# A change to a kernel

A Trainium2 kernel in raw Bass. Each change is traced through the code before it is run; then its result is given, and at the end why.

## The inputs

The reference program's inputs, by name, type and shape:

~~~text
x: float32 [16, 128, 128]
fside_BxSxS_0: float32 [16, 128, 128]
itok_B_0_5: int32 [16]
itok_B_0_2: int32 [16]
itok_B_0_7: int32 [16]
L0_cond_braak_embed: float32 [6, 128]
L0_attn_Wq: float32 [128, 128]
L0_attn_Wk: float32 [128, 128]
L0_attn_Wv: float32 [128, 128]
L0_attn_Wo: float32 [128, 128]
L0_cond2_Wi0: float32 [5, 128, 512]
L0_cond2_Wi1: float32 [5, 128, 512]
L0_cond2_Wo: float32 [5, 512, 128]
L0_cond2_sWi0: float32 [128, 512]
L0_cond2_sWi1: float32 [128, 512]
L0_cond2_sWo: float32 [512, 128]
L0_cond2_g0: float32 [256, 128]
L0_cond2_g1: float32 [128, 2]
L0_ffn_Wg: float32 [128, 8]
L0_ffn_bg: float32 [8]
L0_ffn_We: float32 [8, 128, 128]
L0_ffn_be: float32 [8, 128]
L1_cond_W1: float32 [128, 32]
L1_cond_b1: float32 [32]
L1_cond_v: float32 [32]
L1_attn_Wq: float32 [128, 128]
L1_attn_Wk: float32 [128, 128]
L1_attn_Wv: float32 [128, 256]
L1_attn_Wg: float32 [128, 256]
L1_attn_Wo: float32 [256, 128]
L1_attn_gn_weight: float32 [64]
L1_cond2_weight: float32 [8, 128, 128]
L1_cond2_bias: float32 [8, 128]
L1_ffn_w1: float32 [512, 128]
L1_ffn_b1: float32 [512]
L1_ffn_w2: float32 [128, 512]
L1_ffn_b2: float32 [128]
~~~

## The kernel

This version passes the check below. Parts that the changes do not touch are left out, as marked.

~~~python
from contextlib import ExitStack
import concourse.bass as bass
from concourse import mybir
F32 = mybir.dt.float32
BF16 = mybir.dt.bfloat16
F16 = mybir.dt.float16
FP8 = mybir.dt.float8e4
I32 = mybir.dt.int32
ALU = mybir.AluOpType
ACT = mybir.ActivationFunctionType
AX = mybir.AxisListType.X
P = 128
B = 16
NEG = -1.0e30
H0, DH0 = 16, 8
HQ = 4
QUARTERS = H0 // HQ
E0, FF = 5, 512
FC = FF // P
NE = 8
A1 = 32
H1, DV1 = 4, 64
VD = H1 * DV1
PAIR = 2
PAIRS = B // PAIR
def ge(eng, sem, count):
    if isinstance(count, int) and count <= 0:
        return
    eng.wait_ge(sem, count)
def apart(eng, passed):
    eng.sem_inc(passed, 1)
def row(t):
    return slice(t, t + 1) if isinstance(t, int) else bass.ds(t, 1)
def steps(eng, lag, step, ahead=0, count=B):
    head = (lag + 3) // 2 * 2
    last = (count - ahead) // 2 * 2
    for t in range(head):
        step(t, t % 2, t // 2)
    with eng.Fori(head // 2, last // 2) as k:
        step(2 * k, 0, k)
        step(2 * k + 1, 1, k)
    for t in range(last, count + lag):
        step(t, t % 2, t // 2)
def live(t, lag, count=B):
    return not isinstance(t, int) or 0 <= t - lag < count
def layer0_attention(nc, D, on, mask_loads):
    sb, sem, bank, xx, ident, idx, load = on.sb, on.sem, on.bank, on.xx, on.ident, on.idx, on.load
    emb = sb("emb", [P, 6, P])
    kt = sb("kt", [P, B, P])
    vs = sb("vs", [P, 2, P])
    wqk = sb("wqk", [P, 4, P])
    wv = sb("wv", [P, P])
    wo = sb("wo", [P, P])
    rope0 = sb("rope0", [P, 4, P])
    own = sb("own", [P, HQ])
    identb = sb("identb", [P, P], BF16)
    causalf = sb("causalf", [P, P])
    causal = sb("causal", [P, HQ, P], BF16)
    qts = sb("qts", [P, 2, P])
    nmc = sb("nmc", [P, 2])
    pc = sb("pc", [P, 2, P])
    sumc = sb("sumc", [P, 2])
    rc = sb("rc", [P, 2])
    pn = sb("pn", [P, 2, P])
    pts = sb("pts", [P, 2, P])
    yts = sb("yts", [P, 2, P])
    rtmp = sb("rtmp", [P, 4, P])
    qkr = sb("qkr", [P, 2, 2, P])
    kbd = sb("kbd", [P, 2, HQ, P])
    vz = sb("vz", [P, 2, H0, 32])
    nmh = sb("nmh", [P, 2, HQ])
    ph = sb("ph", [P, 2, HQ, P])
    pth = sb("pth", [P, 2, HQ, P])
    sumh = sb("sumh", [P, 2, H0])
    rh = sb("rh", [P, H0, DH0])
    rhs_ = sb("rhs", [P, H0])
    rbt = sb("rbt", [P, P])
    aot = sb("aot", [P, P])
    s_idx, s_ident, s_x, s_emb, s_wqk, s_wvo, s_rope0, s_small0 = (sem(n) for n in (
        "s_idx", "s_ident", "s_x", "s_emb", "s_wqk", "s_wvo", "s_rope0", "s_small0"))
    s_in = [sem("s_in_first"), sem("s_in_rest")]
    s_vs = [sem("s_vs0"), sem("s_vs1")]
    (a_bf, a_zero, a_qt, a_s, a_max, a_exp, a_rec, a_pn, a_ptp, a_pt, a_ytp, a_yt, a_qk, a_vp, a_v, a_rt, a_rope, a_kbd,
     a_hs, a_hm, a_he, a_ht, a_hev_d, a_hev_a, a_pv, a_rs, a_rh, a_rbp, a_rb, a_aot, a_ow, a_x) = (sem(n) for n in (
         "a_bf", "a_zero", "a_qt", "a_s", "a_max", "a_exp", "a_rec", "a_pn", "a_ptp", "a_pt", "a_ytp", "a_yt", "a_qk",
         "a_vp", "a_v", "a_rt", "a_rope", "a_kbd", "a_hs", "a_hm", "a_he", "a_ht", "a_hev_d", "a_hev_a", "a_pv", "a_rs",
         "a_rh", "a_rbp", "a_rb", "a_aot", "a_ow", "a_x"))
    FIRST = 4
    with nc.Block() as block:
        @block.sync
        def _(sp):
            sp.dma_start(idx[:, :, :], D["idx"]).then_inc(s_idx, 16)
            sp.dma_start(emb[:, :, :], D["emb"]).then_inc(s_emb, 16)
            sp.dma_start(xx[:, 1, 0:FIRST], D["xt"][:, 0:FIRST]).then_inc(s_in[0], 16)
            sp.dma_start(kt[:, 0:FIRST], D["kt"][:, 0:FIRST]).then_inc(s_in[0], 16)
            def step(t, p, k):
                ge(sp, a_ytp, t - 1)
                sp.dma_start(vs[:, p, :], D["v"][row(t)].rearrange("o t d -> (o t) d")).then_inc(s_vs[p], 16)
                if isinstance(t, int) and t == 1:
                    sp.dma_start(xx[:, 1, FIRST:B], D["xt"][:, FIRST:B]).then_inc(s_in[1], 16)
                    sp.dma_start(kt[:, FIRST:B], D["kt"][:, FIRST:B]).then_inc(s_in[1], 16)
                    sp.dma_start(xx[:, 0], D["x"]).then_inc(s_x, 16)
            steps(sp, 0, step)
            sp.wait_ge(s_idx, 16)
            mask_loads(sp)
        @block.gpsimd
        def _(pool):
            pool.memset(vz[:, :, :, :], 0.0).then_inc(a_zero, 1)
            pool.wait_ge(s_idx, 16)
            pool.wait_ge(s_emb, 16)
            pool.wait_ge(s_small0, 32)
            pool.wait_ge(s_in[0], 32)
            def step(t, p, k):
                if t == 3 if isinstance(t, int) else False:
                    pool.wait_ge(s_in[1], 32)
                if live(t, -1):
                    c, q = t + 1, 1 - p
                    stage = pool.value_load(idx[0:1, 0, row(c)], min_val=0, max_val=5)
                    ge(pool, a_s, c - 1)
                    apart(pool, on.passed_pool)
                    pool.tensor_tensor(qts[:, q, :], xx[:, 1, row(c), :].rearrange("p o s -> p (o s)"),
                                       emb[:, bass.ds(stage, 1), :].rearrange("p o s -> p (o s)"),
                                       ALU.add).then_inc(a_qt, 1)
                if live(t, 0):
                    ge(pool, a_rope, t + 1)
                    ge(pool, a_hs, 4 * (t - 1))
                    apart(pool, on.passed_pool)
                    for j in range(HQ):
                        ins = pool.tensor_scalar(kbd[:, p, j, :], qkr[:, p, 1, :], own[:, j:j + 1], 1.0, ALU.mult, ALU.mult)
                    ins.then_inc(a_kbd, 1)
            step(-1, 1, -1)
            steps(pool, 0, step, ahead=1)
        @block.tensor
        def _(pe):
            pe.wait_ge(s_in[0], 32)
            pe.wait_ge(s_ident, 16)
            pe.wait_ge(s_wqk, 16)
            pe.wait_ge(s_wvo, 32)
            pe.wait_ge(a_bf, 2)
            def scores(h, q, g):
                n = 4 * h + g
                b = bank[3 + g % 2]
                ge(pe, a_he, n - 1)
                if g == 0:
                    ge(pe, a_kbd, h + 1)
                pe.matmul(b, qkr[32 * g:32 * g + 32, q, 0, :], kbd[32 * g:32 * g + 32, q, :, :],
                          start=True, stop=False)
                pe.matmul(b, identb[:, :], causal[:, :, :], start=False, stop=True).then_inc(a_hs, 1)
            def turn(h, g):
                n = 4 * h + g
                b = bank[5 + g % 2]
                ge(pe, a_he, n + 1)
                ge(pe, a_hev_d if g % 2 == 0 else a_hev_a, 2 * h + g // 2)
                for j in range(HQ):
                    ins = pe.transpose(b[:, j * P:(j + 1) * P], ph[:, g % 2, j, :], ident[:, :])
                ins.then_inc(a_ht, 1)
            def weigh(h, q, g):
                ge(pe, a_hev_d if g % 2 == 0 else a_hev_a, 2 * h + g // 2 + 1)
                if g == 0:
                    ge(pe, a_v, h + 1)
                    ge(pe, a_aot, h)
                for j in range(HQ):
                    ins = pe.matmul(bank[7][32 * g:32 * g + 32, 0:P], vz[:, q, HQ * g + j, :], pth[:, g % 2, j, :],
                                    start=(j == 0), stop=(j == HQ - 1), tile_position=(0, 32 * g))
                ins.then_inc(a_pv, 1)
            def step(t, p, k):
                c, h, o = t, t - 1, t - 2
                q = 1 - p
                if isinstance(t, int) and t == 3:
                    pe.wait_ge(s_in[1], 32)
                if live(t, 1):
                    scores(h, q, 0)
                if live(t, 2):
                    turn(o, 3)
                    ge(pe, a_rh, o + 1)
                    ge(pe, a_x, o)
                    pe.transpose(bank[1][:, 0:P], rh[:, :, :].rearrange("p h d -> p (h d)"), ident[:, :]).then_inc(a_rbp, 1)
                    weigh(o, p, 2)
                if live(t, 0):
                    ge(pe, a_pt, c + 1)
                    ge(pe, s_vs[p], 16 * (k + 1))
                    pe.matmul(bank[0][:, 0:P], vs[:, p, :], pts[:, p, :], start=True, stop=True).then_inc(a_ytp, 1)
                if live(t, 1):
                    scores(h, q, 1)
                    turn(h, 0)
                if live(t, 2):
                    weigh(o, p, 3)
                if live(t, 0):
                    ge(pe, a_yt, c + 1)
                    ge(pe, a_rt, c)
                    for j in range(4):
                        ins = pe.matmul(bank[2][:, j * P:(j + 1) * P], wqk[:, j, :], yts[:, p, :], start=True, stop=True)
                    ins.then_inc(a_qk, 1)
                    pe.matmul(bank[0][:, 0:P], yts[:, p, :], wv[:, :], start=True, stop=True).then_inc(a_vp, 1)
                if live(t, 1):
                    scores(h, q, 2)
                    turn(h, 1)
                    weigh(h, q, 0)
                if live(t, -1):
                    ge(pe, a_qt, c + 2)
                    ge(pe, a_v, c + 1)
                    pe.matmul(bank[0][:, 0:P], qts[:, q, :], kt[:, row(c + 1), :], start=True, stop=True).then_inc(a_s, 1)
                if live(t, 1):
                    scores(h, q, 3)
                if live(t, 2):
                    ge(pe, a_aot, o + 1)
                    pe.matmul(bank[1][:, 0:P], aot[:, :], wo[:, :], start=True, stop=True)
                    pe.matmul(bank[1][:, P:2 * P], wo[:, :], aot[:, :], start=True, stop=True).then_inc(a_ow, 1)
                if live(t, 1):
                    turn(h, 2)
                    weigh(h, q, 1)
                if live(t, -1):
                    ge(pe, a_pn, c + 2)
                    pe.transpose(bank[0][:, 0:P], pn[:, q, :], ident[:, :]).then_inc(a_ptp, 1)
            step(-1, 1, -1)
            steps(pe, 2, step, ahead=1)
        @block.scalar
        def _(act):
            act.dma_start(ident[:, :], D["ident"]).then_inc(s_ident, 16)
            act.dma_start(wqk[:, :, :], D["wqk"]).then_inc(s_wqk, 16)
            act.dma_start(wv[:, :], D["wv"]).then_inc(s_wvo, 16)
            act.dma_start(wo[:, :], D["wo"]).then_inc(s_wvo, 16)
            act.dma_start(causalf[:, :], D["causal"]).then_inc(s_small0, 16)
            act.dma_start(own[:, :], D["own"]).then_inc(s_small0, 16)
            act.dma_start(rope0[:, :, :], D["rope0"]).then_inc(s_rope0, 16)
            act.wait_ge(a_zero, 1)
            def exps(h, q, g):
                ge(act, a_hm, 4 * h + g + 1)
                ge(act, a_ht, 4 * h + g - 1)
                if g == 0:
                    ge(act, a_rs, h - 1)
                for j in range(HQ):
                    ins = act.activation(ph[:, g % 2, j, :], bank[3 + g % 2][:, j * P:(j + 1) * P], ACT.Exp,
                                         bias=nmh[:, g % 2, j:j + 1], accum_out=sumh[:, q, HQ * g + j:HQ * g + j + 1])
                ins.then_inc(a_he, 1)
            def turned(h, g):
                ge(act, a_ht, 4 * h + g + 1)
                ge(act, a_pv, 4 * h + g - 1)
                act.activation(pth[:, g % 2, :, :], bank[5 + g % 2], ACT.Copy).then_inc(a_hev_a, 1)
            act.preload_act_table(ACT.Exp)
            def step(t, p, k):
                c, h, o = t, t - 1, t - 2
                q = 1 - p
                if isinstance(t, int) and t == 3:
                    load.start(act, "gated")
                    load.start(act, "mixture")
                if isinstance(t, int) and t == B - 1:
                    for group in ("pooling", "retention", "quantized"):
                        load.start(act, group)
                if live(t, 2):
                    turned(o, 3)
                if live(t, 1):
                    exps(h, q, 0)
                if live(t, 0):
                    ge(act, a_ytp, c + 1)
                    ge(act, a_vp, c - 1)
                    act.activation(yts[:, p, :], bank[0][:, 0:P], ACT.Copy).then_inc(a_yt, 1)
                if live(t, 2):
                    ge(act, a_rbp, o + 1)
                    ge(act, a_aot, o)
                    act.activation(rbt[:, :], bank[1][:, 0:P], ACT.Copy).then_inc(a_rb, 1)
                if live(t, 1):
                    exps(h, q, 1)
                if live(t, 0):
                    ge(act, a_vp, c + 1)
                    ge(act, a_pv, 4 * (c - 1))
                    for j in range(HQ):
                        ins = act.activation(vz[:, p, j:H0:HQ, DH0 * j:DH0 * (j + 1)],
                                             bank[0][:, 0:P].rearrange("p (g j d) -> p g j d", g=4, j=HQ)[:, :, j, :],
                                             ACT.Copy)
                    ins.then_inc(a_v, 1)
                if live(t, 1):
                    turned(h, 1)
                    exps(h, q, 2)
                if live(t, -1):
                    ge(act, a_max, c + 2)
                    ge(act, a_pn, c)
                    act.activation(pc[:, q, :], bank[0][:, 0:P], ACT.Exp, bias=nmc[:, q:q + 1],
                                   accum_out=sumc[:, q:q + 1]).then_inc(a_exp, 1)
                if live(t, 1):
                    exps(h, q, 3)
                if live(t, -1):
                    ge(act, a_ptp, c + 2)
                    ge(act, a_ytp, c)
                    act.activation(pts[:, q, :], bank[0][:, 0:P], ACT.Copy).then_inc(a_pt, 1)
            step(-1, 1, -1)
            steps(act, 2, step, ahead=1)
        @block.vector
        def _(dve):
            dve.wait_ge(s_ident, 16)
            dve.tensor_copy(identb[:, :], ident[:, :]).then_inc(a_bf, 1)
            dve.wait_ge(s_small0, 32)
            dve.tensor_copy(causal[:, :, :], causalf[:, :].unsqueeze(1).to_broadcast([P, HQ, P])).then_inc(a_bf, 1)
            dve.wait_ge(s_rope0, 16)
            def maxima(h, g):
                ge(dve, a_hs, 4 * h + g + 1)
                ge(dve, a_he, 4 * h + g - 1)
                dve.tensor_reduce(nmh[:, g % 2, :], bank[3 + g % 2].rearrange("p (h k) -> p h k", h=HQ), AX, ALU.max,
                                  negate=True).then_inc(a_hm, 1)
            def turned(h, g):
                ge(dve, a_ht, 4 * h + g + 1)
                ge(dve, a_pv, 4 * h + g - 1)
                dve.tensor_copy(pth[:, g % 2, :, :], bank[5 + g % 2]).then_inc(a_hev_d, 1)
            def step(t, p, k):
                c, h, o = t, t - 1, t - 2
                q = 1 - p
                if live(t, 2):
                    ge(dve, a_he, 4 * (o + 1))
                    dve.reciprocal(rhs_[:, :], sumh[:, p, :]).then_inc(a_rs, 1)
                    ge(dve, a_rs, o + 1)
                    ge(dve, a_rbp, o)
                    dve.tensor_copy(rh[:, :, :], rhs_[:, :].unsqueeze(2).to_broadcast([P, H0, DH0])).then_inc(a_rh, 1)
                if live(t, 1):
                    maxima(h, 0)
                    maxima(h, 1)
                    turned(h, 0)
                if live(t, 2):
                    ge(dve, a_pv, 4 * (o + 1))
                    ge(dve, a_rb, o + 1)
                    ge(dve, a_ow, o)
                    dve.tensor_tensor(aot[:, :], bank[7][:, 0:P], rbt[:, :], ALU.mult).then_inc(a_aot, 1)
                if live(t, 0):
                    ge(dve, a_qk, c + 1)
                    ge(dve, a_rope, c)
                    dve.tensor_tensor(rtmp[:, :, :], bank[2].rearrange("p (j s) -> p j s", j=4), rope0[:, :, :],
                                      ALU.mult).then_inc(a_rt, 1)
                    ge(dve, a_rt, c + 1)
                    ge(dve, a_hs, 4 * (c - 1))
                    ge(dve, a_kbd, c - 1)
                    dve.tensor_tensor(qkr[:, p, :, :], rtmp[:, 0:4:2, :], rtmp[:, 1:4:2, :], ALU.add).then_inc(a_rope, 1)
                if live(t, 1):
                    maxima(h, 2)
                if live(t, -1):
                    ge(dve, a_s, c + 2)
                    ge(dve, a_exp, c)
                    dve.tensor_reduce(nmc[:, q:q + 1], bank[0][:, 0:P], AX, ALU.max, negate=True).then_inc(a_max, 1)
                if live(t, 1):
                    maxima(h, 3)
                if live(t, -1):
                    ge(dve, a_exp, c + 2)
                    dve.reciprocal(rc[:, q:q + 1], sumc[:, q:q + 1]).then_inc(a_rec, 1)
                    ge(dve, a_rec, c + 2)
                    ge(dve, a_ptp, c)
                    dve.tensor_scalar(pn[:, q, :], pc[:, q, :], rc[:, q:q + 1], None, ALU.mult).then_inc(a_pn, 1)
                if live(t, 1):
                    turned(h, 2)
                if live(t, 2):
                    if isinstance(t, int) and t == 2:
                        dve.wait_ge(s_x, 16)
                    ge(dve, a_ow, o + 1)
                    both = xx[:, :, row(o), :]
                    dve.tensor_tensor(both, bank[1][:, 0:2 * P].rearrange("p (a n) -> p a n", a=2), both,
                                      ALU.add).then_inc(a_x, 1)
            step(-1, 1, -1)
            steps(dve, 2, step, ahead=1)
def layer0_gated_ffn(nc, D, on):
    sb, sem, bank, xx, idx, load = on.sb, on.sem, on.bank, on.xx, on.idx, on.load
    ewi = sb("ewi", [P, 2, 2, FF])
    ewo = sb("ewo", [P, 2, FC, P])
    gel = sb("gel", [P, 2, FF])
    hid = sb("hid", [P, 2, 2, FF])
    est = sb("est", [P, 2, B, P])
    hgate = sb("hgate", [P, B])
    lg = sb("lg", [P, 2, B])
    mg = sb("mg", [P, B])
    dg = sb("dg", [P, 2, B])
    eg = sb("eg", [P, 2, B])
    sg = sb("sg", [P, B])
    rg = sb("rg", [P, B])
    wg = sb("wgt", [P, 2, B])
    est1 = sb("est1", [P, B, P])
    s_ew = [sem("s_ew0"), sem("s_ew1")]
    b_up = [sem("b_up_e"), sem("b_up_s")]
    b_gel = [sem("b_gel_e"), sem("b_gel_s")]
    b_hid = [sem("b_hid_e"), sem("b_hid_s")]
    b_dn = [sem("b_dn_e"), sem("b_dn_s")]
    b_est, b_g, b_relu, b_l, b_lc, b_m, b_d, b_e, b_s, b_r, b_w, b_sh, b_c = (sem(n) for n in (
        "b_est", "b_g", "b_relu", "b_l", "b_lc", "b_m", "b_d", "b_e", "b_s", "b_r", "b_w", "b_sh", "b_c"))
    with nc.Block() as block:
        @block.sync
        def _(sp):
            def step(t, p, k):
                ge(sp, b_dn[0], t - 1)
                e = sp.value_load(idx[0:1, 1, row(t)], min_val=0, max_val=E0 - 1)
                sp.dma_start(ewi[:, p, 0, :], D["ewi0"][bass.ds(e, 1)].rearrange("o d f -> (o d) f")).then_inc(s_ew[p], 16)
                sp.dma_start(ewi[:, p, 1, :], D["ewi1"][bass.ds(e, 1)].rearrange("o d f -> (o d) f")).then_inc(s_ew[p], 16)
                sp.dma_start(ewo[:, p, :, :], D["ewo"][bass.ds(e, 1)].rearrange("o p c d -> (o p) c d")).then_inc(s_ew[p], 16)
            steps(sp, 0, step)
        @block.tensor
        def _(pe):
            load.wait(pe, "gated")
            def up(t, w, wi):
                ge(pe, b_hid[w], t)
                for j in range(2):
                    for c in range(FC):
                        ins = pe.matmul(bank[2 * w + j][:, c * P:(c + 1) * P], wi[:, j, c * P:(c + 1) * P],
                                        xx[:, 1, row(t), :], start=True, stop=True)
                ins.then_inc(b_up[w], 1)
            def down(t, p, w, w_out):
                ge(pe, b_hid[w], t + 1)
                for c in range(FC):
                    ins = pe.matmul(bank[4 + p][:, w * P:(w + 1) * P], w_out[:, c, :], hid[:, p, w, c * P:(c + 1) * P],
                                    start=(c == 0), stop=(c == FC - 1))
                ins.then_inc(b_dn[w], 1)
            def step(t, p, k):
                if live(t, 0):
                    up(t, 1, load["swi"])
                if live(t, 1):
                    ge(pe, b_est, t - 2)
                    down(t - 1, 1 - p, 0, ewo[:, 1 - p])
                if live(t, 0):
                    ge(pe, s_ew[p], 48 * (k + 1))
                    up(t, 0, ewi[:, p])
                if live(t, 1):
                    down(t - 1, 1 - p, 1, load["swo"])
            steps(pe, 1, step)
            pe.wait_ge(b_est, B)
            pe.matmul(bank[6][:, 0:B], load["g0"][:, 0, :], est[:, 0, :, 0], start=True, stop=False)
            pe.matmul(bank[6][:, 0:B], load["g0"][:, 1, :], est[:, 1, :, 0], start=False, stop=True).then_inc(b_g, 1)
            pe.wait_ge(b_relu, 1)
            pe.matmul(bank[7][:, 0:B], load["g1"][:, 0, :], hgate[:, :], start=True, stop=True)
            pe.matmul(bank[7][:, B:2 * B], load["g1"][:, 1, :], hgate[:, :], start=True, stop=True).then_inc(b_l, 1)
        @block.scalar
        def _(act):
            act.preload_act_table(ACT.Gelu_apprx_tanh)
            def step(t, p, k):
                for w, lag in ((1, 0), (0, 0)):
                    if live(t, lag):
                        ge(act, b_up[w], t + 1)
                        ge(act, b_hid[w], t)
                        act.activation(gel[:, w, :], bank[2 * w], ACT.Gelu_apprx_tanh).then_inc(b_gel[w], 1)
                    if w == 1 and live(t, 2):
                        o = t - 2
                        ge(act, b_dn[0], o + 1)
                        ge(act, b_dn[1], o + 1)
                        act.activation(est[:, :, row(o), :], bank[4 + p][:, 0:2 * P].rearrange("p (w s) -> p w s", w=2),
                                       ACT.Copy).then_inc(b_est, 1)
            steps(act, 2, step)
            act.preload_act_table(ACT.Exp)
            act.wait_ge(b_d, 1)
            act.activation(eg[:, :, :], dg[:, :, :], ACT.Exp).then_inc(b_e, 1)
            act.wait_ge(b_w, 1)
            for b in range(B):
                act.activation(est1[:, b, :], est[:, 1, b, :], ACT.Copy, scale=wg[:, 1, b:b + 1]).then_inc(b_sh, 1)
        @block.vector
        def _(dve):
            def step(t, p, k):
                for w in (1, 0):
                    ge(dve, b_gel[w], t + 1)
                    ge(dve, b_dn[w], t - 1)
                    dve.tensor_tensor(hid[:, p, w, :], gel[:, w, :], bank[2 * w + 1], ALU.mult).then_inc(b_hid[w], 1)
            steps(dve, 0, step)
            dve.wait_ge(b_g, 1)
            dve.tensor_scalar(hgate[:, :], bank[6][:, 0:B], 0.0, None, ALU.max).then_inc(b_relu, 1)
            dve.wait_ge(b_l, 1)
            dve.tensor_copy(lg[:, :, :], bank[7][:, 0:2 * B].rearrange("p (w b) -> p w b", w=2)).then_inc(b_lc, 1)
            dve.wait_ge(b_lc, 1)
            dve.tensor_tensor(mg[:, :], lg[:, 0, :], lg[:, 1, :], ALU.max).then_inc(b_m, 1)
            dve.wait_ge(b_m, 1)
            dve.tensor_tensor(dg[:, :, :], lg[:, :, :], mg[:, :].unsqueeze(1).to_broadcast([P, 2, B]),
# ... lines 461 to 474 left out
def layer0_mixture(nc, D, on):
    sb, sem, bank, xx, ident, load = on.sb, on.sem, on.bank, on.xx, on.ident, on.load
    L = sb("L", [P, B, NE])
# ... lines 478 to 513 left out
    with nc.Block() as block:
        @block.gpsimd
        def _(pool):
            def step(t, p, k):
                if live(t, 0):
                    ge(pool, c_y, t - 1)
                    pool.tensor_copy(c2s[:, p, :], on.c2t[:, row(t), :].rearrange("p o s -> p (o s)")).then_inc(c_c2, 1)
                if live(t, 2):
                    ge(pool, c_xs, t - 1)
                    pool.tensor_copy(xx[:, 0, row(t - 2), :].rearrange("p o s -> p (o s)"), xs[:, p, :]).then_inc(c_xx, 1)
            steps(pool, 2, step)
        @block.tensor
        def _(pe):
            load.wait(pe, "mixture")
            for b in range(B):
                ins = pe.matmul(bank[6][:, b * NE:(b + 1) * NE], on.c2t[:, b, :], load["wgate"][:, :], start=True, stop=True)
# ... lines 530 to 532 left out
            def step(t, p, k):
                if live(t, 0):
                    ge(pe, c_c2, t + 1)
                    ge(pe, c_lo, t - 1)
                    ge(pe, c_hi, t - 1)
                    for j in range(2):
                        b = bank[2 * p + j]
                        pe.matmul(b, ones3[:, :], beb[:, j * 512:(j + 1) * 512], start=True, stop=False)
                        ins = pe.matmul(b, c2s[:, p, :], load["we"][:, j * 512:(j + 1) * 512], start=False, stop=True)
                    ins.then_inc(c_y, 1)
                if live(t, 2):
                    o = t - 2
                    ge(pe, c_xs, o + 1)
                    ge(pe, c_xt, o - 1)
                    pe.transpose(bank[4 + p][:, 0:P], xs[:, p, :], ident[:, :]).then_inc(c_xp, 1)
# ... lines 548 to 553 left out
            def step(t, p, k):
                if live(t, 0):
                    ge(act, c_y, t + 1)
                    ge(act, c_ys, t - 1)
                    for e in range(4):
                        ins = act.activation(yw[:, p, e, :], bank[2 * p][:, e * P:(e + 1) * P], ACT.Copy,
                                             scale=gs[:, row(t), e:e + 1].rearrange("p o e -> p (o e)"))
                    ins.then_inc(c_lo, 1)
                if live(t, 2):
                    o = t - 2
                    ge(act, c_xp, o + 1)
                    act.activation(xx[:, 1, row(o), :], bank[4 + p][:, 0:P], ACT.Copy).then_inc(c_xt, 1)
            steps(act, 2, step)
        @block.vector
        def _(dve):
            load.wait(dve, "mixture")
            n = [0]
            def own(ins, sem):
                ins.then_inc(sem, 1)
# ... lines 573 to 593 left out
            def wide(a):
                return a[:, :].unsqueeze(2).to_broadcast([P, B, NE])
            dve.wait_ge(c_l, 1)
            own(dve.tensor_tensor(L[:, :, :], lb, load["bg"][:, :].unsqueeze(1).to_broadcast([P, B, NE]), ALU.add), c_t)
            dve.wait_ge(c_t, 1)
            own(dve.tensor_reduce(m1[:, :], L[:, :, :], AX, ALU.max), c_t)
            dve.wait_ge(c_t, 2)
            own(dve.tensor_tensor(eq1[:, :, :], L[:, :, :], wide(m1), ALU.is_equal), c_t)
            dve.wait_ge(c_t, 3)
            own(dve.tensor_tensor(rk1[:, :, :], eq1[:, :, :], rank, ALU.mult), c_t)
            dve.wait_ge(c_t, 4)
            own(dve.tensor_reduce(k1[:, :], rk1[:, :, :], AX, ALU.max), c_t)
            dve.wait_ge(c_t, 5)
            own(dve.tensor_tensor(o1[:, :, :], rk1[:, :, :], wide(k1), ALU.is_equal), c_t)
            dve.wait_ge(c_t, 6)
            own(dve.scalar_tensor_tensor(L2[:, :, :], o1[:, :, :], NEG, L[:, :, :], ALU.mult, ALU.add), c_t)
            dve.wait_ge(c_t, 7)
            own(dve.tensor_reduce(m2[:, :], L2[:, :, :], AX, ALU.max), c_t)
            dve.wait_ge(c_t, 8)
            dve.tensor_tensor(dd[:, :], m2[:, :], m1[:, :], ALU.subtract).then_inc(c_r, 1)
# ... lines 614 to 616 left out
            dve.wait_ge(c_t, 10)
            own(dve.tensor_reduce(k2[:, :], rk2[:, :, :], AX, ALU.max), c_t)
            dve.wait_ge(c_t, 11)
            own(dve.tensor_tensor(o2[:, :, :], rk2[:, :, :], wide(k2), ALU.is_equal), c_t)
# ... lines 621 to 632 left out
            def step(t, p, k):
                if live(t, 0):
                    ge(dve, c_y, t + 1)
                    ge(dve, c_ys, t - 1)
                    dve.tensor_tensor(yw[:, p, 4:8, :], bank[2 * p + 1].rearrange("p (e o) -> p e o", e=4),
                                      gs[:, row(t), 4:8].rearrange("p o e -> p (o e)").unsqueeze(2).to_broadcast([P, 4, P]),
                                      ALU.mult).then_inc(c_hi, 1)
                if live(t, 1):
                    o, q = t - 1, 1 - p
                    ge(dve, c_lo, o + 1)
                    ge(dve, c_hi, o + 1)
                    ge(dve, c_xs, o - 1)
                    dve.tensor_reduce(ys[:, q, :], yw[:, q, :, :].rearrange("p e o -> p o e"), AX, ALU.add).then_inc(c_ys, 1)
                    ge(dve, c_ys, o + 1)
                    ge(dve, c_xp, o - 1)
                    ge(dve, c_xx, o - 1)
                    dve.tensor_tensor(xs[:, q, :], xx[:, 0, row(o), :].rearrange("p o s -> p (o s)"), ys[:, q, :],
                                      ALU.add).then_inc(c_xs, 1)
            steps(dve, 1, step)
def layer1_attention(nc, D, on):
    sb, sem, bank, xx, ident, load, mk = on.sb, on.sem, on.bank, on.xx, on.ident, on.load, on.mk
# ... lines 654 to 685 left out
    with nc.Block() as block:
# ... lines 687 to 691 left out
            def step(t, p, k):
                if live(t, 0):
                    ge(pool, d_zp, t - 1)
                    pool.tensor_copy(xd[:, p, :], xx[:, 0, row(t), :].rearrange("p o s -> p (o s)")).then_inc(d_xd, 1)
                if live(t, 3):
                    q = 1 - p
                    ge(pool, e_ss, t - 2)
                    ge(pool, e_cg, t - 4)
                    apart(pool, on.passed_pool)
                    pool.tensor_scalar(sv[:, :], ss[:, q, :], 1e-5, 1.0, ALU.add, ALU.mult).then_inc(e_sv, 1)
                    ge(pool, e_sv, t - 2)
                    pool.tensor_tensor(rs[:, q, :], sv[:, :], half[:, :], ALU.pow).then_inc(e_rs, 1)
            steps(pool, 3, step)
        @block.tensor
        def _(pe):
            load.wait(pe, "pooling")
            load.wait(pe, "retention")
            pe.wait_ge(e_wo, 2)
            def step(t, p, k):
                q = 1 - p
                if live(t, 0):
                    ge(pe, d_pt, t - 1)
                    pe.matmul(bank[6][0:A1, 0:P], load["w1a"][:, :], xx[:, 1, row(t), :], start=True, stop=True).then_inc(d_u, 1)
                if live(t, 3):
                    ge(pe, e_sd, t - 2)
                    ge(pe, e_v, t - 2)
                    ge(pe, e_cg, t - 3)
                    for h in range(H1):
                        ins = pe.matmul(bank[3][:, h * DV1:(h + 1) * DV1], sd[:, q, h, :], v1[:, q, h * DV1:(h + 1) * DV1],
                                        start=True, stop=True)
                    ins.then_inc(e_o, 1)
                if live(t, 2):
                    ge(pe, d_z, t - 1)
                    ge(pe, e_rt, t - 2)
                    for j in range(4):
                        ins = pe.matmul(bank[0][:, j * P:(j + 1) * P], load["wqk1"][:, j, :], zs[:, p, :], start=True, stop=True)
                    ins.then_inc(e_qk, 1)
                if live(t, 0):
                    ge(pe, d_th, t + 1)
                    ge(pe, d_z, t - 1)
                    pe.matmul(bank[7][:, 0:P], load["vb"][:, :], th[:, p, :], start=True, stop=True).then_inc(d_sc, 1)
                if live(t, 2):
                    ge(pe, e_zg, t - 2)
                    pe.matmul(bank[1], zs[:, p, :], load["wvg"][:, :], start=True, stop=True).then_inc(e_vg, 1)
                if live(t, 1):
                    ge(pe, d_pn, t)
                    ge(pe, d_th, t + 1 if live(t, 0) else B)
                    pe.transpose(bank[6][:, 0:P], pnd[:, q, :], ident[:, :]).then_inc(d_tp, 1)
                if live(t, 4):
                    ge(pe, e_ct, t - 3)
                    ge(pe, e_x, t - 4)
                    for c in range(2):
                        pe.matmul(bank[5][:, 0:P], cgt[:, p, c * P:(c + 1) * P], wo1g[:, c, :], start=(c == 0), stop=(c == 1))
                if live(t, 2):
                    ge(pe, e_qbd, t - 1)
                    ge(pe, e_sd, t - 2)
                    pe.matmul(bank[2], qk1[:, p, 1, :], qbd[:, p, :, :], start=True, stop=True).then_inc(e_st, 1)
                if live(t, 4):
                    for c in range(2):
                        ins = pe.matmul(bank[5][:, P:2 * P], wo1g[:, c, :], cgt[:, p, c * P:(c + 1) * P], start=(c == 0), stop=(c == 1))
                    ins.then_inc(e_ow, 1)
                if live(t, 3):
                    ge(pe, e_cg, t - 2)
                    ge(pe, e_ct, t - 3)
                    for c in range(2):
                        ins = pe.transpose(bank[4][:, c * P:(c + 1) * P], cg[:, q, c * P:(c + 1) * P], ident[:, :])
                    ins.then_inc(e_tp, 1)
                if live(t, 1):
                    ge(pe, d_pt, t)
                    ge(pe, d_xd, t)
                    ge(pe, d_sm, t + 1 if live(t, 0) else B)
                    pe.matmul(bank[7][:, 0:P], xd[:, q, :], pdt[:, q, :], start=True, stop=True).then_inc(d_zp, 1)
            steps(pe, 4, step)
        @block.scalar
        def _(act):
            load.wait(act, "pooling")
            act.preload_act_table(ACT.Exp)
            act.wait_ge(e_zero, 1)
            def step(t, p, k):
                q = 1 - p
                if live(t, 2):
                    ge(act, d_zp, t - 1)
                    ge(act, e_vg, t - 3)
                    act.activation(zs[:, p, :], bank[7][:, 0:P], ACT.Copy).then_inc(d_z, 1)
                if live(t, 0):
                    ge(act, d_u, t + 1)
                    ge(act, d_sc, t - 1)
                    act.activation(th[:, p, :], bank[6][0:A1, 0:P], ACT.Tanh, bias=load["b1a"][:, 0:1]).then_inc(d_th, 1)
                if live(t, 3):
                    ge(act, e_o, t - 2)
                    ge(act, e_ss, t - 4)
                    act.activation(sq[:, q, :], bank[3][:, 0:VD], ACT.Square, scale=DV1 ** -0.5).then_inc(e_sq, 1)
                if live(t, 2):
                    ge(act, e_rope, t - 1)
                    ge(act, e_st, t - 3)
                    for h in range(H1):
                        r = slice(32 * h, 32 * h + 32)
                        ins = act.activation(qbd[r, p, h, :], qk1[r, p, 0, :], ACT.Copy)
                    ins.then_inc(e_qbd, 1)
                    ge(act, e_vg, t - 1)
                    ge(act, e_o, t - 3)
                    act.activation(v1[:, p, :], bank[1][:, 0:VD], ACT.Copy).then_inc(e_v, 1)
                    ge(act, e_zg, t - 3)
                    act.activation(tg[:, p, :], bank[1][:, VD:2 * VD], ACT.Tanh, scale=0.5).then_inc(e_tg, 1)
                if live(t, 0):
                    ge(act, d_nm, t + 1)
                    ge(act, d_pn, t - 1)
                    act.activation(pd[:, p, :], sm[:, p, :], ACT.Exp, bias=nmd[:, p:p + 1],
                                   accum_out=sumd[:, p:p + 1]).then_inc(d_e, 1)
                if live(t, 1):
                    ge(act, d_tp, t)
                    ge(act, d_zp, t - 2)
                    act.activation(pdt[:, q, :], bank[6][:, 0:P], ACT.Copy).then_inc(d_pt, 1)
                if live(t, 3):
                    ge(act, e_tp, t - 2)
                    ge(act, e_ow, t - 4)
                    act.activation(cgt[:, q, :], bank[4][:, 0:VD], ACT.Copy).then_inc(e_ct, 1)
            steps(act, 3, step)
        @block.vector
        def _(dve):
            load.wait(dve, "retention")
            for c in range(2):
                dve.tensor_scalar(wo1g[:, c, :], load["wo1"][:, c, :], load["gn"][:, 0:1], 0.5, ALU.mult, ALU.mult).then_inc(e_wo, 1)
            dve.wait_ge(on.s_mk, 16 * B)
            def step(t, p, k):
                q = 1 - p
                if live(t, 3):
                    ge(dve, e_sq, t - 2)
                    ge(dve, e_rs, t - 4)
                    dve.tensor_reduce(ss[:, q, :], sq[:, q, :].rearrange("p (h d) -> p h d", h=H1), AX, ALU.add).then_inc(e_ss, 1)
                if live(t, 2):
                    ge(dve, e_qk, t - 1)
                    ge(dve, e_rope, t - 2)
                    dve.tensor_tensor(rtm[:, :, :], bank[0].rearrange("p (j s) -> p j s", j=4), load["rope1"][:, :, :],
                                      ALU.mult).then_inc(e_rt, 1)
                    ge(dve, e_rt, t - 1)
                    ge(dve, e_st, t - 3)
                    ge(dve, e_qbd, t - 3)
                    dve.tensor_tensor(qk1[:, p, :, :], rtm[:, 0:4:2, :], rtm[:, 1:4:2, :], ALU.add).then_inc(e_rope, 1)
                if live(t, 0):
                    ge(dve, d_sc, t + 1)
                    ge(dve, d_e, t - 1)
                    dve.tensor_tensor(sm[:, p, :], bank[7][:, 0:P], mk[:, row(t), 0:P].rearrange("p o s -> p (o s)"),
                                      ALU.add).then_inc(d_sm, 1)
                    ge(dve, d_sm, t + 1)
                    dve.tensor_reduce(nmd[:, p:p + 1], sm[:, p, :], AX, ALU.max, negate=True).then_inc(d_nm, 1)
                if live(t, 3):
                    ge(dve, e_rs, t - 2)
                    ge(dve, e_tp, t - 4)
                    for h in range(H1):
                        c = slice(h * DV1, (h + 1) * DV1)
                        ins = dve.scalar_tensor_tensor(cg[:, q, c], bank[3][:, c], rs[:, q, h:h + 1], zg[:, q, c],
                                                       ALU.mult, ALU.mult)
                    ins.then_inc(e_cg, 1)
                if live(t, 2):
                    ge(dve, e_tg, t - 1)
                    ge(dve, e_cg, t - 3)
                    dve.scalar_tensor_tensor(zg[:, p, :], tg[:, p, :], 1.0, bank[1][:, VD:2 * VD], ALU.add,
                                             ALU.mult).then_inc(e_zg, 1)
                    ge(dve, e_st, t - 1)
                    ge(dve, e_o, t - 3)
                    dve.tensor_tensor(sd[:, p, :, :], bank[2].rearrange("p (h i) -> p h i", h=H1), load["decay"][:, :, :],
                                      ALU.mult).then_inc(e_sd, 1)
                if live(t, 0):
                    ge(dve, d_e, t + 1)
                    dve.tensor_tensor(dend[:, p:p + 1], sumd[:, p:p + 1], mk[:, row(t), P:P + 1].rearrange("p o s -> p (o s)"),
                                      ALU.mult).then_inc(d_den, 1)
                    ge(dve, d_den, t + 1)
                    dve.reciprocal(rd[:, p:p + 1], dend[:, p:p + 1]).then_inc(d_r, 1)
                    ge(dve, d_r, t + 1)
                    ge(dve, d_tp, t - 1)
                    dve.tensor_scalar(pnd[:, p, :], pd[:, p, :], rd[:, p:p + 1], None, ALU.mult).then_inc(d_pn, 1)
                if live(t, 4):
                    ge(dve, e_ow, t - 3)
                    both = xx[:, :, row(t - 4), :]
                    dve.tensor_tensor(both, bank[5][:, 0:2 * P].rearrange("p (a n) -> p a n", a=2), both,
                                      ALU.add).then_inc(e_x, 1)
            steps(dve, 4, step)
def layer1_quantized_ffn(nc, D, on, out):
    sb, sem, bank, xx, idx, load = on.sb, on.sem, on.bank, on.xx, on.idx, on.load
    W = PAIR * P
# ... lines 873 to 882 left out
    def pair(g):
        return slice(PAIR * g, PAIR * g + PAIR) if isinstance(g, int) else bass.ds(PAIR * g, PAIR)
    with nc.Block() as block:
        @block.sync
        def _(sp):
            def step(g, p, k):
                if live(g, 2, PAIRS):
                    ge(sp, f_fin, g - 1)
                    sp.dma_start(out[pair(g - 2)].rearrange("b s d -> s b d"), fin[:, p, :, :]).then_inc(s_out[p], 16)
            steps(sp, 2, step, count=PAIRS)
            sp.wait_ge(s_out[0], 16 * (PAIRS // 2))
            sp.wait_ge(s_out[1], 16 * (PAIRS // 2))
        @block.gpsimd
        def _(pool):
            load.wait(pool, "quantized")
            def step(g, p, k):
                ge(pool, f_ys, g - 1)
                apart(pool, on.passed_pool)
                for b in range(PAIR):
                    e = pool.value_load(idx[0:1, 2, row(PAIR * g + b)], min_val=0, max_val=7)
                    ins = pool.tensor_copy(wsel[:, p, b, :], load["wsub"][:, bass.ds(e, 1), :].rearrange("p o d -> p (o d)"))
                ins.then_inc(f_w, 1)
            steps(pool, 0, step, count=PAIRS)
        @block.tensor
        def _(pe):
            load.wait(pe, "quantized")
            pe.wait_ge(f_q, 2)
            def step(g, p, k):
                q = 1 - p
                if live(g, 0, PAIRS):
                    ge(pe, f_w, g + 1)
                    ge(pe, f_ys, g - 1)
                    for b in range(PAIR):
                        ins = pe.matmul(bank[p][:, b * P:(b + 1) * P], wsel[:, p, b, 0:P], xx[:, 1, row(PAIR * g + b), :],
                                        start=True, stop=True)
                    ins.then_inc(f_y, 1)
                if live(g, 1, PAIRS):
                    ge(pe, f_ys, g)
                    ge(pe, f_hq, g - 2)
                    for c in range(FC):
                        ins = pe.matmul(bank[2 + 2 * q + c // 2][:, c % 2 * W:(c % 2 + 1) * W], load["w1f"][:, c, :],
                                        ysb[:, q, :], start=True, stop=True)
                    ins.then_inc(f_h, 1)
                if live(g, 2, PAIRS):
                    ge(pe, f_hq, g - 1)
                    ge(pe, f_o16, g - 3)
                    apart(pe, on.passed_pe)
                    for b in range(PAIR):
                        for c in range(FC):
                            ins = pe.matmul(bank[6 + p][:, b * P:(b + 1) * P], hq[:, p, c, b * P:(b + 1) * P], wq8[:, c, :],
                                            start=(c == 0), stop=(c == FC - 1))
                    ins.then_inc(f_o, 1)
            steps(pe, 2, step, count=PAIRS)
        @block.scalar
        def _(act):
            load.wait(act, "quantized")
            def step(g, p, k):
                ge(act, f_h, g + 1)
                ge(act, f_o, g - 1)
                apart(act, on.passed_act)
                for c in range(FC):
                    ins = act.activation(hq[:, p, c, :], bank[2 + 2 * p + c // 2][:, c % 2 * W:(c % 2 + 1) * W], ACT.Relu,
                                         bias=load["b1f"][:, c:c + 1], saturate=False)
                ins.then_inc(f_hq, 1)
            steps(act, 0, step, count=PAIRS)
        @block.vector
        def _(dve):
            load.wait(dve, "quantized")
            dve.tensor_copy(wq8[:, :, :], load["w2f"][:, :, :], saturate=False).then_inc(f_q, 1)
            dve.tensor_copy(bq[:, :], load["b2f"][:, :]).then_inc(f_q, 1)
            dve.wait_ge(f_q, 2)
            def step(g, p, k):
                if live(g, 0, PAIRS):
                    ge(dve, f_y, g + 1)
                    ge(dve, f_h, g - 1)
                    for b in range(PAIR):
                        ins = dve.tensor_scalar(ysb[:, p, b * P:(b + 1) * P], bank[p][:, b * P:(b + 1) * P],
                                                wsel[:, p, b, P:P + 1], None, ALU.add)
                    ins.then_inc(f_ys, 1)
                if live(g, 2, PAIRS):
                    ge(dve, f_o, g - 1)
                    ge(dve, f_fin, g - 3)
                    dve.tensor_tensor(o16[:, p, :, :], bank[6 + p][:, 0:W].rearrange("p (b d) -> p b d", b=PAIR),
                                      bq[:, :].unsqueeze(1).to_broadcast([P, PAIR, P]), ALU.add).then_inc(f_o16, 1)
                    ge(dve, f_o16, g - 1)
                    ge(dve, s_out[p], 16 * (k - 1))
                    dve.tensor_tensor(fin[:, p, :, :], o16[:, p, :, :], xx[:, 0, pair(g - 2), :], ALU.add).then_inc(f_fin, 1)
            steps(dve, 2, step, count=PAIRS)
class Loads:
    def __init__(self, sb, sem, D):
        self.sb, self.sem, self.D, self.groups, self.sems, self.tensors = sb, sem, D, {}, {}, {}
    def add(self, group, name, shape, dt=F32):
        if group not in self.groups:
            self.groups[group], self.sems[group] = [], self.sem("s_weights_" + group)
        self.groups[group].append(name)
        self.tensors[name] = self.sb(name, shape, dt)
    def __getitem__(self, name):
        return self.tensors[name]
    def start(self, eng, group):
        for name in self.groups[group]:
            eng.dma_start(self.tensors[name][:], self.D[name]).then_inc(self.sems[group], 16)
    def wait(self, eng, group):
        eng.wait_ge(self.sems[group], 16 * len(self.groups[group]))
class Chip:
    pass
def build(nc, D, out, last_phase=5):
    with ExitStack() as ctx:
        on = Chip()
        on.sb = lambda name, shape, dt=F32: ctx.enter_context(nc.sbuf_tensor(name, shape, dt))
        on.sem = lambda name: ctx.enter_context(nc.semaphore(name))
        ps = ctx.enter_context(nc.psum_tensor("ps", [P, 8, 512], F32))
# ... lines 994 to 1001 left out
        load = on.load = Loads(on.sb, on.sem, D)
        load.add("gated", "swi", [P, 2, FF])
        load.add("gated", "swo", [P, FC, P])
        load.add("gated", "g0", [P, 2, P])
        load.add("gated", "g1", [P, 2, P])
        load.add("mixture", "wgate", [P, NE])
        load.add("mixture", "we", [P, NE * P])
        load.add("mixture", "bg", [P, NE])
        load.add("mixture", "rank", [P, NE])
        load.add("mixture", "be", [3, NE * P])
        load.add("mixture", "sel3", [3, 3])
        load.add("pooling", "w1a", [P, A1])
        load.add("pooling", "vb", [A1, P])
        load.add("pooling", "b1a", [A1, 1])
        load.add("retention", "wqk1", [P, 4, P])
        load.add("retention", "wvg", [P, 2 * VD])
        load.add("retention", "rope1", [P, 4, P])
        load.add("retention", "decay", [P, H1, P])
        load.add("retention", "wo1", [P, 2, P])
        load.add("retention", "gn", [P, 1])
        load.add("quantized", "w1f", [P, FC, P])
        load.add("quantized", "wsub", [P, 8, P + 1])
        load.add("quantized", "b1f", [P, FC])
        load.add("quantized", "w2f", [P, FC, P])
        load.add("quantized", "b2f", [P, P])
        def mask_loads(sp):
            with sp.Fori(0, B) as b:
                kind = sp.value_load(on.idx[0:1, 1, bass.ds(b, 1)], min_val=0, max_val=E0 - 1)
                sp.dma_start(on.mk[:, bass.ds(b, 1), :].rearrange("p o s -> p (o s)"),
                             D["masks"][bass.ds(kind, 1)].rearrange("o j l -> (o j) l")).then_inc(on.s_mk, 16)
        def phase(part, *more):
            with ExitStack() as scratch:
                on.sb = lambda name, shape, dt=F32: scratch.enter_context(nc.sbuf_tensor(name, shape, dt))
                part(nc, D, on, *more)
# ... lines 1036 to 1042 left out
        if last_phase >= 5:
            phase(layer1_quantized_ffn, out)
        else:
            src = {0: on.xx[:, 0], 1: on.c2t, 2: on.xx[:, 0], 3: on.xx[:, 0], 4: on.xx[:, 0]}[last_phase]
            s_dbg = on.sem("s_dbg")
            with nc.Block() as block:
                @block.sync
                def _(sp):
                    for g in load.groups:
                        load.wait(sp, g)
                    sp.wait_ge(on.s_mk, 16 * B)
                    sp.dma_start(out.rearrange("b s d -> s b d"), src[:, :, :]).then_inc(s_dbg, 16)
                    sp.wait_ge(s_dbg, 16)
# ... lines 1056 to 1094 left out
    def chunks(w):
        return np.transpose(w.reshape(-1, P, w.shape[-1]), (1, 0, 2))
    def rows(v, n=P):
        return np.broadcast_to(v, (n,) + v.shape)
# ... lines 1099 to 1121 left out
def kernel(**inputs):
    import numpy as np
    import concourse.bacc as bacc
    from concourse.bass_utils import run_bass_kernel_spmd
    nc = bacc.Bacc("TRN2", target_bir_lowering=False, num_devices=1)
    arrays, D = {}, {}
    for name, a in {**layouts({k: np.asarray(v) for k, v in inputs.items()}), **constants()}.items():
        a = np.ascontiguousarray(a)
        arrays[f"in_{name}"] = a
        D[name] = nc.dram_tensor(f"in_{name}", a.shape, mybir.dt.from_np(a.dtype), kind="ExternalInput").ap()
    out = nc.dram_tensor("out_0_dram", (B, P, P), F32, kind="ExternalOutput").ap()
# ... lines 1133 to 1135 left out
~~~

## The check

Each version is built for the chip and then run in the instruction-level simulator with its race detector on. The run must end, and the outputs must be finite and agree with the reference within bounds. A version can fail by a data race, a semaphore race, a deadlock, NaN or inf, wrong values, a read of memory that it has not written, or a refusal by the build. The simulator fills memory that was never written with NaN and refuses most reads of bytes that still belong to an earlier tile.

## Change 1, to the kernel above

~~~diff
--- before.py
+++ after.py
@@ -100,7 +100,11 @@
                     sp.dma_start(xx[:, 1, FIRST:B], D["xt"][:, FIRST:B]).then_inc(s_in[1], 16)
                     sp.dma_start(kt[:, FIRST:B], D["kt"][:, FIRST:B]).then_inc(s_in[1], 16)
                     sp.dma_start(xx[:, 0], D["x"]).then_inc(s_x, 16)
+                if isinstance(t, int) and t == 3:
+                    load.start(sp, "gated")
             steps(sp, 0, step)
+            for group in ("mixture", "pooling", "retention", "quantized"):
+                load.start(sp, group)
             sp.wait_ge(s_idx, 16)
             mask_loads(sp)
         @block.gpsimd
@@ -241,12 +245,6 @@
             def step(t, p, k):
                 c, h, o = t, t - 1, t - 2
                 q = 1 - p
-                if isinstance(t, int) and t == 3:
-                    load.start(act, "gated")
-                    load.start(act, "mixture")
-                if isinstance(t, int) and t == B - 1:
-                    for group in ("pooling", "retention", "quantized"):
-                        load.start(act, group)
                 if live(t, 2):
                     turned(o, 3)
                 if live(t, 1):
~~~

### Trace

1. The diff, hunk by hunk.
   - Hunk 1a: `step` of `block.sync` in `layer0_attention` gains `if isinstance(t, int) and t == 3: load.start(sp, "gated")`. It touches `swi`, `swo`, `g0`, `g1` and `s_weights_gated`.
   - Hunk 1b: after `steps(sp, 0, step)`, a Python loop starts "mixture", "pooling", "retention" and "quantized" on SP, ahead of `sp.wait_ge(s_idx, 16)` and `mask_loads(sp)`.
   - Hunk 2: the ACT `step` loses its `t == 3` starts (gated, mixture) and its `t == B - 1` starts (pooling, retention, quantized).

2. Which trips of the SP loop have a Python integer `t`? The call is `steps(sp, 0, step)`, so lag = 0, ahead = 0 and count = 16.
   - `head = (lag + 3) // 2 * 2` gives 3 // 2 * 2 = 2.
   - `last = (count - ahead) // 2 * 2` gives 16.
   - The head runs `step(0, 0, 0)` and `step(1, 1, 0)`.
   - `eng.Fori(1, 8)` then traces the body once, with `step(2 * k, 0, k)` and `step(2 * k + 1, 1, k)`, where `k` is the loop's runtime value.
   - The tail is `range(16, 16)`, which is empty.

3. Does the new condition hold anywhere? At t = 0 and t = 1 the value is an int but not 3. Logical step 3 is `2 * k + 1` with k = 1, inside `Fori`. There `t` is an expression; the file's own `live` and `row` treat such values as non-int. So `isinstance(t, int)` is false, and that test is made once, at trace time. The existing `t == 1` branch is still reached, because 1 is below head = 2. No `dma_start` for the gated group is emitted by hunk 1a.

4. Compare the removed place. ACT calls `steps(act, 2, step, ahead=1)`: head = 5 // 2 * 2 = 4, so t = 3 was an int there and both starts were emitted. Also last = 15 // 2 * 2 = 14, so t = 15 was an int in the tail. Lag 2 is what made the condition work; lag 0 does not have it.

5. Could another line start "gated"? Hunk 1b's tuple is mixture, pooling, retention, quantized, without gated. `Loads.add` only allocates and records names. `Loads.start` is the only printed method that increments `self.sems[group]`. The passing code had its one gated start in the deleted ACT line. Parts of `build` and `layer0_gated_ffn` are left out; the diff does not alter them, and no printed line there supplies the start.

6. Who waits on it? In `layer0_gated_ffn`, the PE block begins with `load.wait(pe, "gated")`. Four names were added (`swi`, `swo`, `g0`, `g1`), so the wait is `wait_ge(s_weights_gated, 64)`. The semaphore stays at 0, so PE never issues `up(0, 1, load["swi"])`.

7. The consequence on the other engines in that phase:
   - ACT needs `b_up[1]` to be 1 before its first Gelu; only PE increments it.
   - DVE needs `b_gel[1]` to be 1, which comes from ACT.
   - SP runs t = 0 and 1 freely, because `ge(sp, b_dn[0], t - 1)` is skipped for counts at or below 0. At t = 2 it waits for `b_dn[0]` to be 1, which only PE raises.

   All four stop for ever. PE's wait stands before any read of `swi`, so no unwritten byte is read first.

8. Does attention itself reach its end, or fail sooner? SP's `vs` loads keep their `ge(sp, a_ytp, t - 1)` and per-parity semaphores. At k = 7, t = 15 it needs `a_ytp` at 14, which PE supplies by step 13. The ACT block loses only DMA issues, and no wait in attention depends on them. Attention therefore completes its compute.

9. Do the late starts on SP race? Their targets come from `on.sb` bound to the outer `ctx`, before `phase` rebinds it to scratch, so they are not shared with attention scratch. Each group has its own semaphore, waited at its full total: mixture 6 × 16 = 96, pooling 48, retention 96, quantized 80. The Trainium skill's DMA page says completion is not FIFO and only the full increment means the data landed; a wait for the whole group's total meets that. The operands are ordinary DRAM to SBUF loads, legal on SP.

10. `mask_loads` now sits behind those DMA issues. It still follows `sp.wait_ge(s_idx, 16)`, and `s_idx` is raised by SP's first DMA. DVE's `wait_ge(on.s_mk, 16 * B)` comes in a later phase. Delay only, no fault.

11. Weighing: the regrouped loads of hunk 1b hold, but the gated load disappears at trace time because step 3 lies inside `Fori` on SP. PE's wait for 64 on a semaphore at 0 is certain on every schedule, and it precedes every use of the missing data. The forecast is a hang at the start of the gated FFN phase.

Verdict before the run: it deadlocks (chance of passing: 2 in 100).

### Result

The version deadlocked.

~~~text
DeadlockException: Deadlock detected!
simulate(): machine quiescent with 46 timeline(s) still parked — deadlock:
  core 0 I-2003: parked on SemWait { wait: SyncWait { sync_type: semaphore, id: 104, ant_name: Some("s_weights_gated"), wait_mode: sem_ge_imm, wait_value: Some(64), wait_reg: None }, receive_overhead_ns: 29 }
  core 0 I-2224: parked on SemWait { wait: SyncWait { sync_type: semaphore, id: 156, ant_name: Some("b_up_s"), wait_mode: sem_ge_imm, wait_value: Some(1), wait_reg: None }, receive_overhead_ns: 8 }
[cut]
~~~

## Trying a fix

Step 3 found it: the SP branch is never emitted, so I-2003 waits for 64 on `s_weights_gated`, and I-2224 for 1 on `b_up_s`. Both need the load in SP's head. Pool's `t == 3` guard drops its `s_in[1]` wait likewise; t = 1 mends both.

~~~diff
--- before.py
+++ after.py
@@ -101,5 +101,5 @@
                     sp.dma_start(kt[:, FIRST:B], D["kt"][:, FIRST:B]).then_inc(s_in[1], 16)
                     sp.dma_start(xx[:, 0], D["x"]).then_inc(s_x, 16)
-                if isinstance(t, int) and t == 3:
+                if isinstance(t, int) and t == 1:
                     load.start(sp, "gated")
             steps(sp, 0, step)
@@ -116,5 +116,5 @@
             pool.wait_ge(s_in[0], 32)
             def step(t, p, k):
-                if t == 3 if isinstance(t, int) else False:
+                if t == 1 if isinstance(t, int) else False:
                     pool.wait_ge(s_in[1], 32)
                 if live(t, -1):
~~~

SP now emits four gated loads at t = 1, which supply PE's 64. They target storage outside attention's scratch. Pool's revived wait for 32 on `s_in[1]` follows two DMAs that SP issues without waiting for Pool, so no cycle forms. The other groups keep full-total waits. The remaining risk is a fault in a later phase, or in left-out lines, that the deadlock hid; it looks small. Chance of passing: 93 in 100.

The patched version passed the check.

The run confirms that the gated start at t = 1 ends the hang; the patched version was not run on a chip. This cures the fault and gives up the intended start at step 3. The try says that the load must stand in SP's head, which is too strict: a start after `steps(sp, 0, step)`, beside the other groups, would also be emitted. The Pool hunk was not tested alone: the kernel had passed without that wait. Its first needed read is at t = 3, c = 4, so t = 1 also orders the adds for c = 2 and 3, an overlap given up.

## Why change 1 failed

The deciding rule comes from the code: a Python test inside a traced body acts once, at build time, so an integer guard works only where `t` is a Python integer, here on trips outside `Fori`. ACT's lag of 2 put trip 3 in its head and protected the gated start before the change. A chip would hang too (not run): the Trainium skill's page on hangs lists unsatisfiable semaphore waits as a cause, and nothing increments this semaphore.

The trace in hindsight. The forecast was right, and by the real cause. Steps 2 and 3 decided it, and both hold. Steps 6 and 7 match the parked waits. Recounted: ACT head 4 and last 14; group totals 96, 48, 96 and 80.

Step 5 rested partly on left-out lines of `build` and `layer0_gated_ffn`. The parked wait settles that they supply no full set of starts. The failing run does not settle the late-load safety argued in step 9, though the patched version keeps those loads and passes.

The trace did not compare Pool's own `t == 3` guard, where lag 0 and `ahead=1` also give head 2. That guard was silent in the passing kernel already.

To carry over. When a block guarded by `isinstance(t, int) and t == n` moves to another engine's `step`, recompute `head` and `last` from that engine's lag and `ahead`, and check that trip n is a Python integer there. Then match every remaining wait of the moved group to an emitted increment.
